# A change to a kernel

A Trainium2 kernel in Tile. Each change is traced through the code before it is run; then its result is given, and at the end why.

## The inputs

The reference program's inputs, by name, type and shape:

~~~text
L0_attn_x: float32 [4, 512, 128]
L0_attn_norm1_w: float32 [128]
L0_attn_norm2_w: float32 [128]
L0_attn_in_proj_w: float32 [640, 128]
L0_attn_out_proj_w: float32 [128, 128]
L0_attn_fc_w: float32 [512, 128]
L0_attn_proj_w: float32 [128, 512]
L0_ffn_w_up: float32 [512, 128]
L0_ffn_w_down: float32 [128, 512]
L1_attn_q_heads: float32 [128, 128]
L1_attn_k_heads: float32 [128, 128]
L1_attn_v_heads: float32 [128, 128]
L1_attn_output_proj: float32 [128, 128]
L1_ffn_router_w: float32 [128, 8]
L1_ffn_w1: float32 [8, 128, 512]
L1_ffn_b1: float32 [8, 512]
L1_ffn_w2: float32 [8, 512, 128]
L1_ffn_b2: float32 [8, 128]
L1_ffn_sw1: float32 [128, 512]
L1_ffn_sb1: float32 [512]
L1_ffn_sw2: float32 [512, 128]
L1_ffn_sb2: float32 [128]
L2_attn_W_qkv: float32 [128, 384]
L2_attn_b_qkv: float32 [384]
L2_attn_W_proj: float32 [128, 128]
L2_attn_b_proj: float32 [128]
L2_ffn_Win: float32 [128, 64]
L2_ffn_bin_: float32 [64]
L2_ffn_W1: float32 [64, 16]
L2_ffn_b1: float32 [64, 16]
L2_ffn_W2: float32 [64, 16]
L2_ffn_b2: float32 [64]
L2_ffn_Wout: float32 [64, 128]
L2_ffn_bout: float32 [128]
L3_attn_w_qkv: float32 [128, 384]
L3_attn_w_out: float32 [128, 128]
L3_attn_b_out: float32 [128]
L3_attn_void_q: float32 [1, 16, 1, 8]
L3_attn_void_k: float32 [1, 16, 1, 8]
L3_attn_void_v: float32 [1, 16, 1, 8]
L3_attn_attention_trace: float32 [16, 1, 1]
L3_attn_temperature_factor: float32 [16, 1, 1]
L3_ffn_ln_gamma: float32 [128]
L3_ffn_ln_beta: float32 [128]
L3_ffn_router_w: float32 [8, 128]
L3_ffn_gate_up_w: float32 [8, 512, 128]
L3_ffn_down_w: float32 [8, 128, 256]
~~~

## The kernel

This version passes the check below. Parts that the changes do not touch are left out, as marked.

~~~python
import math
from collections import deque
from contextlib import ExitStack
import numpy as np
import concourse.bass as bass
import concourse.tile as tile
from concourse import mybir
from concourse.masks import make_identity
from concourse._compat import with_exitstack
F32 = mybir.dt.float32
F32R = mybir.dt.float32r
BF16 = mybir.dt.bfloat16
I32 = mybir.dt.int32
AF = mybir.ActivationFunctionType
ALU = mybir.AluOpType
AX = mybir.AxisListType
P = 128
NB = 4
S = 512
NT = 4
H = 16
DK = 8
NE = 8
CAP = 640
NS = CAP // P
RES = float(1.0 / np.sqrt(2.0))
LN_EPS = 1e-5
F32EPS = float(np.finfo(np.float32).eps)
NEG = -1.0e30
_STAGES = 8
def _slopes(n):
    start = 2 ** (-(2 ** (-(math.log2(n) - 3))))
    return [start * start**i for i in range(n)]
SLOPES = _slopes(H)
SMALL = (
# ... lines 36 to 38 left out
CF = 860
CS = 220
CT = 430
LAT = 150
class Streams:
    def __init__(self):
        self.now = 0.0
        self.free = {"V": 0.0, "A": 0.0, "G": 0.0}
        self.live = []
        self.done = set()
        self.sem = {}
    def emit(self, pe, *chain, after=0.0):
        t = max(self.now, after)
        if pe:
            self.now = t = t + pe
        for e, ns in chain:
            t = self.free[e] = max(self.free[e], t + LAT) + ns
        return t + LAT
    def add(self, prio, gen, key=None):
        self.live.append([prio, len(self.live), gen, key, 0.0])
    def ready(self, w):
        if w is None:
            return True
        if isinstance(w, (int, float)):
            return w <= self.now
        if isinstance(w, tuple) and w[0] == "sem":
            return self.sem.get(w[1], 0) > 0
        return w in self.done
    def run(self):
        while self.live:
            c = [s for s in self.live if self.ready(s[4])]
            if not c:
                ts = [s[4] for s in self.live if isinstance(s[4], (int, float))]
                assert ts, [(s[3], s[4]) for s in self.live]
                self.now = min(ts)
                continue
            s = min(c, key=lambda v: (v[0], v[1]))
            try:
                s[4] = next(s[2])
            except StopIteration:
                self.live.remove(s)
                self.done.add(s[3])
    def acquire(self, name):
        yield ("sem", name)
        self.sem[name] -= 1
    def release(self, name):
        self.sem[name] += 1
@with_exitstack
def seq_kernel(ctx: ExitStack, tc: tile.TileContext, A: dict, out: bass.AP):
    nc = tc.nc
    ctx.enter_context(nc.allow_low_precision(reason="float32r operands are exact splits"))
    cp = ctx.enter_context(tc.tile_pool(name="cp", bufs=1))
    wp = ctx.enter_context(tc.tile_pool(name="wp", bufs=2))
    ps = ctx.enter_context(tc.tile_pool(name="ps", bufs=4, space=bass.MemoryType.PSUM))
    dp = ctx.enter_context(tc.tile_pool(name="dp", bufs=1, space=bass.MemoryType.DRAM))
    def const(shape, name, dt=F32):
        return cp.tile(shape, dt, tag=name, name=name)
    BUFS = dict(
# ... lines 97 to 100 left out
    SAME = dict(
# ... lines 102 to 110 left out
    def work(shape, tag, dt=F32, bufs=None):
        tag = SAME.get(tag, tag)
        if alt[0] is not None and tag in ALT:
            v = ALT[tag].popleft()
            ALT[tag].append(v)
            n = int(np.prod(shape[1:]))
            v = v[:, :n]
            return v if len(shape) == 2 else v.rearrange("p (a b) -> p a b", a=shape[1]) if len(shape) == 3 else v.rearrange("p (a b c) -> p a b c", a=shape[1], b=shape[2])
        return wp.tile(shape, dt, tag=tag, name=tag, bufs=BUFS.get(tag, bufs or 2))
    def psA():
        return ps.tile([P, 512], F32, tag="A", name="psA", bufs=5)
    def psB():
        return ps.tile([P, 512], F32, tag="B", name="psB", bufs=3)
    S_ = Streams()
    emit = S_.emit
    V, SC, G, T = nc.vector, nc.scalar, nc.gpsimd, nc.tensor
    def wload(layer):
        t = work([P, 4, P], "wq")
        nc.sync.dma_start(t, A[layer + "_w"].rearrange("p (i d) -> p i d", i=4))
        return {k: t[:, i, :] for i, k in enumerate("qkvo")}
    X = {}
# ... lines 132 to 136 left out
        X[b] = work([P, NT, P], "xt")
# ... lines 138 to 158 left out
    AW = {"c": l1w}
# ... lines 160 to 174 left out
    G.iota(iota_s, pattern=[[1, P]], base=0, channel_multiplier=0, allow_small_or_imprecise_dtypes=True)
    iota_h = const([P, 40], "iota_h")
    G.iota(iota_h, pattern=[[P, 40]], base=0, channel_multiplier=0, allow_small_or_imprecise_dtypes=True)
# ... lines 178 to 180 left out
    QS = [const([P, 4, 512], f"QS{i}", F32R) for i in range(2)]
    KS = const([P, 4, 512], "KS", F32R)
    VW = H * 9 + 24
    VA = [const([P, NT, VW], f"VA{i}") for i in range(2)]
    ZK, zc = [], [0]
    def zk_new():
        z = work([P, 4, 512], "zk", dt=F32R)
        G.memset(z.bitcast(F32), 0.0)
        ZK.append(z)
        emit(0, ("G", 1900))
# ... lines 191 to 201 left out
        V.tensor_scalar(mo_sb2, mo_sb2, 2.0, None, op0=ALU.mult)
# ... lines 203 to 212 left out
    def rpow(dst, src, mul, add, n):
        G.tensor_scalar(dst, src, mul, add, op0=ALU.mult, op1=ALU.add)
        G.tensor_tensor(dst, dst, mhalf[:, :n], op=ALU.pow)
    def rsqrt(x, n, tag):
# ... lines 217 to 220 left out
        V.tensor_scalar(yi, xi, 1, None, op0=ALU.logical_shift_right)
# ... lines 222 to 227 left out
        return y
    def layernorm(r, dst=None):
        st = work([P, NT, 6], "ln_st")
        mv = work([P, NT, 2], "ln_mv")
        rs = work([P, NT], "ln_rs")
        for t in range(NT):
            V.bn_stats(st[:, t, :], r[:, t, :])
        for t in range(NT):
            V.bn_aggr(mv[:, t, :], st[:, t, :])
        rpow(rs, mv[:, :, 1], 1.0, LN_EPS, NT)
        dst = r if dst is None else dst
        for t in range(NT):
            V.tensor_scalar(dst[:, t, :], r[:, t, :], mv[:, t, 0:1], rs[:, t : t + 1], op0=ALU.subtract, op1=ALU.mult)
        return dst
    def transpose4(src):
        pt = psA()
        for t in range(NT):
            T.transpose(pt[:, t * P : (t + 1) * P], src[:, t, :], ident)
        return pt
    def toT(src, tag="xT"):
        pt = transpose4(src)
        xT = work([P, 512], tag)
        SC.copy(xT, pt)
        return xT
    def sumsq(x):
        ss = work([P, NT], "ss")
        scr = work([P, P], "sq_scr")
        for t in range(NT):
            V.tensor_tensor_reduce(scr, x[:, t, :], x[:, t, :], 1.0, 0.0, ALU.mult, ALU.add, ss[:, t : t + 1])
        return ss
    def scaled_tok(x, r, eng):
        xs = work([P, NT, P], "xs")
        for t in range(NT):
            eng.tensor_scalar(xs[:, t, :], x[:, t, :], r[:, t : t + 1], None, op0=ALU.mult)
        return xs
    def mm_tok(lhs_list, rhs_list, pt=None):
        pt = psA() if pt is None else pt
        v = pt.rearrange("p (t d) -> p t d", t=NT)
        n = len(lhs_list)
        for t in range(NT):
            for c in range(n):
                T.matmul(v[:, t, :], lhs_list[c][:, t * P : (t + 1) * P], rhs_list[c], start=(c == 0), stop=(c == n - 1))
        return v
    def acc_tok(v, lhs, rhs, first, last):
        for t in range(NT):
            T.matmul(v[:, t, :], lhs[:, t * P : (t + 1) * P], rhs, start=(first and t == 0), stop=(last and t == NT - 1))
    def psT():
        return psA().rearrange("p (t d) -> p t d", t=NT)
    LNC = (("V", 1100), ("G", 1250), ("V", 1000))
    def rmsT(x, nw):
        ss = sumsq(x)
        r = work([P, NT], "rms_r")
        rpow(r, ss, 1.0 / 128, 1e-6, NT)
        xs = scaled_tok(x, r, V)
        yield emit(0, ("V", 800), ("G", 1250), ("V", 800))
        pt = transpose4(xs)
        hT = work([P, 512], "hT")
        SC.activation(hT, pt, AF.Copy, scale=nw[:, 0:1])
        yield emit(CT, ("A", 571))
        return hT
    def l0_attn(b):
        x = X[b]
        h1 = yield from rmsT(x, n1)
        def proj(i):
            pt = psA()
            T.matmul(pt, w_in[:, i * P : (i + 1) * P], h1, start=True, stop=True)
            return pt
# ... lines 295 to 304 left out
        SC.activation(ta, pa, AF.Tanh, bias=1.0, scale=0.5)
        V.tensor_scalar(ta, ta, 0.2, 0.999, op0=ALU.max, op1=ALU.min)
        a = ta
        V.tensor_scalar(a, ta, 0.5, 0.5, op0=ALU.mult, op1=ALU.add)
        t1 = emit(CF, ("A", 478), ("V", 335), ("V", 335))
        yield tq
        pm = psA()
        pmv = pm[:, : NT * H].rearrange("p (t h) -> p t h", t=NT)
        for t in range(NT):
            T.matmul(pmv[:, t, :], q2[:, t * P : (t + 1) * P], hsel, start=True, stop=True)
        rq = work([P, NT * H], "rq")
        V.tensor_scalar(rq, pm[:, : NT * H], 1.0 / DK, F32EPS, op0=ALU.mult, op1=ALU.add)
        rq = rsqrt(rq, NT * H, "rq")
        rqx = work([P, NT, H, DK], "rqx")
        V.tensor_copy(rqx, rq.rearrange("p (t h) -> p t h", t=NT).unsqueeze(3).to_broadcast([P, NT, H, DK]))
        tr = emit(CT, ("V", 3300))
        yield
        pk = proj(1)
        kt = work([P, 512], "kt")
        SC.activation(kt, pk, AF.Tanh)
        emit(CF, ("A", 478))
        yield
        pv = proj(2)
        vs = work([P, 512], "vs")
        SC.copy(vs, pv)
        V.tensor_tensor(kt, pv, kt, op=ALU.mult)
        G.tensor_copy(d1.rearrange("p (c s) -> p c s", s=64)[:, :, 0:1], a.rearrange("p (c s) -> p c s", s=64)[:, :, 0:1])
        pre = work([P, 512], "pre")
        V.tensor_tensor_scan(pre, a, d1, 1.0, ALU.mult, ALU.max)
        V.tensor_scalar(pre, pre, 1e6, 1.0, op0=ALU.mult, op1=ALU.min)
        V.tensor_tensor(kt, kt, pre, op=ALU.mult)
        mem = pre
        V.tensor_tensor_scan(mem, a, kt, 0.0, ALU.mult, ALU.add)
        emit(CF, ("A", 478), ("V", 2700), after=t1)
        yield
        pg = proj(4)
        tg = work([P, 512], "tg")
        SC.activation(tg, pg, AF.Tanh, scale=0.5)
        G.tensor_tensor(kt, tg, vs, op=ALU.mult)
        G.tensor_tensor(kt, vs, kt, op=ALU.subtract)
        V.scalar_tensor_tensor(mem, tg, 1.0, mem, op0=ALU.add, op1=ALU.mult)
        emit(CF, ("A", 478), ("V", 602))
        yield tr
        pr = transpose4(rqx.rearrange("p t h d -> p t (h d)"))
        V.tensor_tensor(qs, pr, qs, op=ALU.mult)
        V.tensor_tensor(qs, qs, mem, op=ALU.mult)
        V.tensor_tensor(qs, qs, kt, op=ALU.add)
        yield emit(CT, ("V", 1800))
        po = mm_tok([qs], [w_o])
        x1 = work([P, NT, P], "x1")
        V.scalar_tensor_tensor(x1, po, 0.5 * RES, x, op0=ALU.mult, op1=ALU.add)
        emit(CF, ("V", 602))
        h2 = yield from rmsT(x1, n2)
        G.tensor_tensor(x, x1, x, op=ALU.add)
        yield from S_.acquire("acc")
        pm2 = psT()
        prev = None
        for c in range(5):
            if c < 4:
                ph = psA()
                T.matmul(ph, w_fc[:, c * P : (c + 1) * P], h2, start=True, stop=True)
                hid = work([P, 512], "hc")
                SC.activation(hid, ph, AF.Tanh, scale=0.5)
                V.scalar_tensor_tensor(hid, hid, 1.0, ph, op0=ALU.add, op1=ALU.mult)
                t = emit(CF, ("A", 478), ("V", 602))
                yield tp if c else None
            if c:
                acc_tok(pm2, prev, w_pr[:, c - 1, :], c == 1, c == 4)
                emit(CF)
                yield t if c == 4 else None
            prev, tp = hid, t
        V.scalar_tensor_tensor(x, pm2, 0.5 * RES, x, op0=ALU.mult, op1=ALU.add)
        X[b] = layernorm(x)
        S_.release("acc")
        yield emit(0, ("V", 602), *LNC)
    def ternary(raw, w):
        n = 512
        red = work([P, 1], "t_red")
        V.tensor_reduce(red, raw, axis=AX.X, op=ALU.add, apply_absolute_value=True)
        pt = psA()
        T.matmul(pt[:, 0:1], onesq, red, start=True, stop=True)
        thr = work([P, 2], "t_thr")
        V.tensor_scalar(thr[:, 0:1], pt[:, 0:1], 0.5 / (P * n), None, op0=ALU.mult)
        V.tensor_scalar(thr[:, 1:2], pt[:, 0:1], -0.5 / (P * n), None, op0=ALU.mult)
        tp = work([P, n], "t_pos")
        V.tensor_scalar(tp, raw, thr[:, 0:1], None, op0=ALU.is_gt)
        V.scalar_tensor_tensor(w, raw, thr[:, 1:2], tp, op0=ALU.is_lt, op1=ALU.subtract)
        V.tensor_scalar(w, w, -1.0, None, op0=ALU.mult)
    def inv_rms(dst, ss, n):
        G.tensor_scalar(dst, ss, 1.0 / n, None, op0=ALU.mult)
        G.tensor_tensor(dst, dst, phalf, op=ALU.pow)
        G.tensor_scalar(dst, dst, 1e-8, None, op0=ALU.add)
        G.tensor_tensor(dst, dst, mone, op=ALU.pow)
    TW = {}
    def l0_ffn(b):
        if not TW:
            tw = work([P, 1156], "tern")
            ternary(up_raw, tw[:, :512])
            ternary(dn_raw, tw[:, 512:1024])
            TW.update(up=tw[:, :512], dn=tw[:, 512:1024].rearrange("p (c d) -> p c d", c=4))
            emit(0, ("V", 4500))
        x = X[b]
        ss = sumsq(x)
        r = work([P, NT], "rms_r")
        inv_rms(r, ss, 128)
        xs = scaled_tok(x, r, V)
        yield emit(0, ("V", 800), ("G", 2500), ("V", 800))
        xnT = toT(xs, tag="hT")
        yield emit(CT, ("A", 478))
        yield from S_.acquire("acc")
        po = psT()
        prev = None
        sqs = []
        for c in range(5):
            if c < 4:
                ph = psA()
                T.matmul(ph, TW["up"][:, c * P : (c + 1) * P], xnT, start=True, stop=True)
                hid = work([P, 512], "hc")
                SC.activation(hid, ph, AF.Gelu)
                sq = work([P, 512], f"gsq{c}")
                SC.activation(sq, hid, AF.Square)
                sqs.append(sq)
                t = emit(CF, ("A", 478), ("A", 478))
                yield tp if c else None
            if c:
                acc_tok(po, prev, TW["dn"][:, c - 1, :], c == 1, c == 4)
                emit(CF)
                yield t if c == 4 else None
            prev, tp = hid, t
        psv = psA()[:, 0:4]
        for t in range(NT):
            for c in range(4):
# ... lines 437 to 441 left out
        for t in range(NT):
            V.scalar_tensor_tensor(x[:, t, :], po[:, t, :], r2[:, t : t + 1], x[:, t, :], op0=ALU.mult, op1=ALU.add)
        X[b] = layernorm(x)
        S_.release("acc")
        yield emit(500, ("V", 100), ("G", 2500), ("V", 900), *LNC)
    PB, AT, ST = {}, {}, {}
    def attn_prep(b, kind, si, kfree):
        w = AW[kind]
        st = AT[b, kind] = {"si": si}
        xT = toT(X[b])
        yield emit(CT, ("A", 478))
        qs = QS[si]
        nc.sync.dma_start(qs[3 : 3 + 16 * 7 + 1 : 16].bitcast(F32), rows[64:72].unsqueeze(1).to_broadcast([8, 4, 512]).bitcast(F32))
        for nm, dst, order3 in (("q", qs, (0, 0, 1)), ("k", KS, (0, 1, 0))):
            pp = psA()
            T.matmul(pp, w[nm], xT, start=True, stop=True)
            hi = work([P, 512], "hi", dt=F32R)
            lo = work([P, 512], "lo", dt=F32R)
            if kind == "a":
                bias = (l2bq if nm == "q" else l2bk)[:, 0:1]
                SC.activation(hi, pp, AF.Identity, bias=bias)
                V.scalar_tensor_tensor(lo, pp, bias, hi.bitcast(F32), op0=ALU.add, op1=ALU.subtract)
            else:
                SC.copy(hi, pp)
                V.tensor_tensor(lo, pp, hi.bitcast(F32), op=ALU.subtract)
            tq = emit(CF, ("A", 520), ("V", 602))
            if kind == "v" and nm == "q":
                yield tq
                pvd = psA()
                pvv = pvd[:, : NT * H].rearrange("p (t h) -> p t h", t=NT)
                for t in range(NT):
# ... lines 473 to 481 left out
            for s_, i in enumerate(order3):
                nc.sync.dma_start(dst[s_ : s_ + 125 : 4].bitcast(F32), (hi, lo)[i].bitcast(F32))
            yield emit(0) + 2500 if nm == "q" else None
        st["kt"] = emit(0) + 2800
        va = VA[si]
        vah = va[:, :, : H * 9].rearrange("p t (h c) -> p t h c", c=9)
        pv = psT()
        for t in range(NT):
            T.matmul(pv[:, t, :], xT[:, t * P : (t + 1) * P], w["v"], start=True, stop=True)
        pvh = pv.rearrange("p t (h d) -> p t h d", d=DK)
        if kind == "a":
            V.tensor_tensor(vah[:, :, :, 0:DK], pvh, PB["l2bv"].rearrange("p (h d) -> p h d", d=DK).unsqueeze(1).to_broadcast([P, NT, H, DK]), op=ALU.add)
        else:
            V.tensor_copy(vah[:, :, :, 0:DK], pvh)
        emit(CF, ("V", 602))
        yield
    def keys_alone(b, kind, g):
        zk = ZK[zc[0] % 3]
        zc[0] += 1
        for i in range(4):
            nc.sync.dma_start(zk[32 * i : 32 * i + 32, i, :].bitcast(F32), KS[32 * i : 32 * i + 32, g, :].bitcast(F32))
        AT[b, kind]["zk", g] = zk
        AT[b, kind]["zt", g] = emit(0) + 3500
    MT, ET = [], []
    def attn_max(b, kind, g):
# ... lines 507 to 510 left out
        for qt in range(NT):
            N = (qt + 1) * P if kind == "c" else 512
            for i in range(4):
                pS = psA()
                T.matmul(pS[:, :N], qs[:, g, qt * P : (qt + 1) * P], zk[:, i, :N], start=True, stop=True)
                if kind == "v":
                    V.tensor_reduce(m[:, qt, i : i + 1], pS, axis=AX.X, op=ALU.max)
# ... lines 518 to 522 left out
        if kind == "v":
# ... lines 524 to 527 left out
            V.tensor_tensor(pvs, sv, m, op=ALU.subtract)
            SC.activation(pvoid[:, :, g, :], pvs, AF.Exp)
        mm = work([P, NT, 8], "mm", dt=F32R)
        V.tensor_scalar(mm[:, :, 0:4], m, -1.0, None, op0=ALU.mult)
        V.scalar_tensor_tensor(mm[:, :, 4:8], m, -1.0, mm[:, :, 0:4].bitcast(F32), op0=ALU.mult, op1=ALU.subtract)
        yield emit(0, ("V", 300))
        pT = psA()
        for t in range(NT):
            T.transpose(pT[:8, t * P : (t + 1) * P], mm[:, t, :].bitcast(F32), ident)
        mT = work([8, 512], "mT", dt=F32R)
        SC.copy(mT, pT[:8])
        yield emit(CT, ("A", 478))
        for w_ in range(2):
            nc.sync.dma_start(qs[3 + 16 * w_ : 3 + 16 * w_ + 97 : 32, g, :].bitcast(F32), mT[4 * w_ : 4 * w_ + 4].bitcast(F32))
        ST["max", b, kind, g] = emit(0) + 2800
    def attn_exp(order):
        lag, pav = None, None
        units = [(b, kind, g, kt) for b, kind in order for g in range(4) for kt in range(NT)]
        def values(b, kind, g, kt, q0, pts, t):
# ... lines 547 to 549 left out
            if kt == 0:
                pav = psA()
            for i in range(4):
                h = 4 * i + g
                T.matmul(pav[32 * i : 32 * i + 32, q0:], va[:, kt, 9 * h : 9 * h + 32], pts[i // 2][:, i % 2, q0:], start=(kt == 0), stop=(kt == NT - 1))
            emit(920 * (512 - q0) / 512)
            if kt == NT - 1:
                av = work([P, 512], "av")
                SC.copy(av, pav)
                S_.add(0.5, attn_norm(b, kind, g, av, emit(0, ("A", 478))), ("norm", b, kind, g))
                S_.done.add(("expg", b, kind, g))
# ... lines 561 to 563 left out
        for b, kind, g, kt in units:
            if kt == 0:
                if lag is not None and ("max", b, kind, g) not in S_.done:
                    yield from values(*lag)
                    lag = None
# ... lines 569 to 577 left out
            for pr in range(2):
                pt = work([P, 2, 512], "pt")
                for jj in range(2):
                    i = 2 * pr + jj
                    h = 4 * i + g
                    pS = psB()
                    T.matmul(pS[:, q0:], zk[:, i, k1 : k1 + P], qs[:, g, q0:], start=True, stop=kind != "a")
                    if kind == "a":
                        T.matmul(pS[:, k1 : k1 + P], identb, adist, start=False, stop=True)
                    sc = {"c": 1.0 / math.sqrt(DK), "a": float(SLOPES[h]), "v": 1.0}[kind]
                    SC.activation(pt[:, jj, q0:], pS[:, q0:], AF.Exp, scale=sc)
                    t = emit(CS * (512 - q0) / 512, ("A", 70 + 0.83 * (512 - q0)))
                    ET.append(t)
# ... lines 591 to 599 left out
                yield ET[-3] - LAT if len(ET) > 2 else None
            if lag is not None:
                yield from values(*lag)
            lag = (b, kind, g, kt, q0, pts, t)
        yield from values(*lag)
    def attn_norm(b, kind, g, av, t):
        yield t
        st = AT[b, kind]
        ot = st["ot"]
        pq = psA()
        for t in range(NT):
            T.transpose(pq[:, t * P : (t + 1) * P], av[:, t * P : (t + 1) * P], ident)
# ... lines 612 to 630 left out
        )
        yield emit(CT, ("V", 650 if kind == "v" else 370))
    def attn_fin(b, kind):
        w = AW[kind]
        x, ot = X[b], AT[b, kind]["ot"]
        if kind != "c":
            bo = PB["l2bo" if kind == "a" else "l3bo"]
            G.tensor_tensor(x, x, bo.unsqueeze(1).to_broadcast([P, NT, P]), op=ALU.add)
        oT = toT(ot.rearrange("p t h d -> p t (h d)"), tag="oT")
        yield emit(CT, ("A", 478))
        po = mm_tok([oT], [w["o"]])
        V.tensor_tensor(x, po, x, op=ALU.add)
        X[b] = layernorm(x)
        yield emit(CF, ("V", 602), *LNC)
    def top1(dst, src, tmp, n):
        mx = work([P, n, 1], "t1_mx")
        V.tensor_reduce(mx, src, axis=AX.X, op=ALU.max)
        V.tensor_tensor(tmp, src, mx.to_broadcast([P, n, NE]), op=ALU.is_equal)
        V.tensor_tensor(tmp, tmp, ebase.unsqueeze(1).to_broadcast([P, n, NE]), op=ALU.mult)
        V.tensor_reduce(mx, tmp, axis=AX.X, op=ALU.max)
        V.tensor_tensor(dst, tmp, mx.to_broadcast([P, n, NE]), op=ALU.is_equal)
    def softmax_e(lg, n, eps=None):
        mx = work([P, n, 1], "t1_mx")
        V.tensor_reduce(mx, lg, axis=AX.X, op=ALU.max)
        V.tensor_tensor(lg, lg, mx.to_broadcast([P, n, NE]), op=ALU.subtract)
        SC.activation(lg, lg, AF.Exp)
        V.tensor_reduce(mx, lg, axis=AX.X, op=ALU.add)
        if eps:
            V.tensor_scalar(mx, mx, eps, None, op0=ALU.add)
        V.reciprocal(mx, mx)
        V.tensor_tensor(lg, lg, mx.to_broadcast([P, n, NE]), op=ALU.mult)
    NN = NB * NT
    J1, J3 = 2 * 2 * NT + NE - 1, 2 * NT + NE - 1
    lg = const([P, NN, NE], "lg")
    gm = const([P, NN, 2, NE], "gm")
    gr = const([P, NN + 1, 2, NE], "gr")
    V.memset(gr[:, 0], 0.0)
    gpos = const([P, NN, 2], "gpos")
    xd = [dp.tile([2 * S, P], F32, name=f"xd{p}") for p in range(NB // 2)]
    GT = {}
    def choices(m, g):
        tmp = work([P, NT, NE], "g_tmp", bufs=1)
        g2 = work([P, NT, NE], "g_g2", bufs=1)
        top1(m[:, :, 0], g, tmp, NT)
        V.tensor_tensor(g2, g, m[:, :, 0], op=ALU.mult)
        V.tensor_tensor(g2, g, g2, op=ALU.subtract)
        top1(m[:, :, 1], g2, tmp, NT)
    def pick(dst, m, v, tmp):
        V.tensor_tensor(tmp, m, v, op=ALU.mult)
        V.tensor_reduce(dst, tmp, axis=AX.X, op=ALU.add)
    def positions(m, r):
        pp = psA()[:, : NT * 2 * NE]
        T.matmul(pp, tri, m.rearrange("p t c e -> p (t c e)"), start=True, stop=False)
        T.matmul(pp, onesq, r.rearrange("p t c e -> p (t c e)"), start=False, stop=True)
        return pp.rearrange("p (t c e) -> p t c e", t=NT, c=2)
    def pack(m, pos, r0, r1, nt, J, nums, name):
        yield from S_.acquire("pack")
        pc = psA()[:, : 4 * NE].rearrange("p (a c e) -> p a c e", a=2, c=2)
        T.matmul(pc[:, 0], onesq, r0, start=True, stop=True)
        T.matmul(pc[:, 1], onesq, r1, start=True, stop=True)
        cnt = work([P, 2, 2, NE], "k_cnt", bufs=1)
        V.tensor_copy(cnt, pc)
# ... lines 693 to 699 left out
        V.tensor_reduce(tl, t16, axis=AX.X, op=ALU.add)
# ... lines 701 to 703 left out
        V.tensor_tensor(tl, cum, tl, op=ALU.subtract)
# ... lines 705 to 709 left out
        slot = work([P, nt, 2], "k_slot", bufs=1)
        for h in range(nt // NT):
            pick(slot[:, h * NT : (h + 1) * NT], m[:, h * NT : (h + 1) * NT], base.unsqueeze(1).to_broadcast([P, NT, 2, NE]), tmp)
        V.tensor_tensor(slot, slot, pos, op=ALU.add)
# ... lines 714 to 724 left out
        V.tensor_reduce(ej, tj, axis=AX.X, op=ALU.add)
# ... lines 726 to 728 left out
        K = 2 * NT
        yield emit(0, ("V", 2000))
        rows_ = []
        for h in range(nt // NT):
# ... lines 733 to 743 left out
            yield emit(0, ("V", 2000))
            pt = psA()[:, : 2 * J]
            for k in range(K):
                T.matmul(pt, ol[:, k], rhs[:, k].rearrange("p a c -> p (a c)"), start=(k == 0), stop=(k == K - 1))
# ... lines 748 to 755 left out
        V.scalar_tensor_tensor(tab, rw[:, J:], float(P), rw[:, :J], op0=ALU.mult, op1=ALU.add)
        GT[name] = (idx, tab, eix)
        S_.release("pack")
        yield emit(0, ("V", 300))
    def expert_tiles(name, src, nrows, wsrc, wlen, J, first, second):
        idx, tab, eix = GT[name]
        dst = dp.tile([J * P, P], F32, name="y_" + name)
        GT["y", name] = dst
        def fetch(j):
            xe = work([P, P], "me_x")
            we = work([P, 1156], "me_w")
            for t_, s_, n_, ix in ((xe, src, nrows, tab), (we[:, :wlen], wsrc, NE * P, eix)):
                G.indirect_dma_start(
                    out=t_, out_offset=None, in_=s_, in_offset=bass.IndirectOffsetOnAxis(ap=ix[:, j : j + 1], axis=0),
                    bounds_check=n_ - 1, oob_is_err=False,
                )
            return xe, we, emit(0, ("G", 2100)) + 3000
        yield from S_.acquire("moe")
        yield from S_.acquire("bulk")
        def tokens(xe, we, t):
            yield t
            pt = psA()
            T.transpose(pt[:, :P], xe, ident)
            xeT = work([P, P], "me_t")
            SC.copy(xeT, pt[:, :P])
            return xeT, we, emit(110, ("A", 200))
        q = deque(fetch(j) for j in range(2))
        cur = yield from tokens(*q.popleft())
        lag = None
        for j in range(J + 1):
            nxt = None
            if j < J:
                xeT, we, t = cur
                yield t
                nxt = (we, *first(j, we, xeT))
            if j + 1 < J:
                cur = yield from tokens(*q.popleft())
            if lag is not None:
                wl, hid, t = lag
                yield t
                py = psA()[:, :P]
                ye = work([P, P], "me_y")
                t = second(py, hid, wl, ye)
                if j + 2 <= J:
                    yield None
            if j + 2 < J:
                q.append(fetch(j + 2))
            if lag is not None:
                yield t
                nc.sync.dma_start(dst[(j - 1) * P : j * P], ye)
            lag = nxt
        S_.release("moe")
        S_.release("bulk")
        yield emit(0, ("A", 200)) + 2500
    def l1_first(j, we, xeT):
        ph = psA()
        for c in range(4):
            T.matmul(ph[:, c * P : (c + 1) * P], we[:, c * P : (c + 1) * P], xeT, start=True, stop=True)
        u = work([P, 4, P], "t0" if j % 2 else "t2")
        V.tensor_tensor(u, ph.rearrange("p (c s) -> p c s", c=4), we[:, 1024:1028].unsqueeze(2).to_broadcast([P, 4, P]), op=ALU.add)
        hid = work([P, 4, P], "t1" if j % 2 else "t3")
        SC.activation(hid, u, AF.Tanh, scale=0.5)
        V.scalar_tensor_tensor(hid, hid, 1.0, u, op0=ALU.add, op1=ALU.mult)
        return hid, emit(CF, ("V", 602), ("A", 478), ("V", 602))
    def l1_second(py, hid, we, ye):
        for c in range(4):
            T.matmul(py, hid[:, c], we[:, 512 + c * P : 512 + (c + 1) * P], start=(c == 0), stop=(c == 3))
        V.scalar_tensor_tensor(ye, py, 0.5, we[:, 1028:1156], op0=ALU.mult, op1=ALU.add)
        return emit(CF, ("V", 200))
    def l3_first(j, we, xeT):
        ph = psA()
        for c in range(4):
            T.matmul(ph[:, c * P : (c + 1) * P], we[:, c * P : (c + 1) * P], xeT, start=True, stop=True)
        hid = work([P, 4, P], "t1" if j % 2 else "t3")
        pg, pu = ph[:, :256].rearrange("p (c s) -> p c s", c=2), ph[:, 256:].rearrange("p (c s) -> p c s", c=2)
        SC.activation(hid[:, 2:4], pg, AF.Tanh, scale=0.5)
        V.scalar_tensor_tensor(hid[:, 2:4], hid[:, 2:4], 1.0, pg, op0=ALU.add, op1=ALU.mult)
        V.tensor_tensor(hid[:, 0:2], pu, hid[:, 2:4], op=ALU.mult)
        return hid, emit(CF, ("A", 280), ("V", 330), ("V", 330))
    def l3_second(py, hid, we, ye):
        for c in range(2):
            T.matmul(py, hid[:, c], we[:, 512 + c * P : 512 + (c + 1) * P], start=(c == 0), stop=(c == 1))
        SC.activation(ye, py, AF.Copy, scale=0.5)
        return emit(CF / 2, ("A", 200))
    def combine(b, name, t0, weight):
        x = X[b]
        idx = GT[name][0]
        for t in range(NT):
            for i in range(2):
                yg = work([P, P], "yg")
                G.indirect_dma_start(
                    out=yg, out_offset=None, in_=GT["y", name],
                    in_offset=bass.IndirectOffsetOnAxis(ap=idx[:, t0 + t, i : i + 1], axis=0),
                    bounds_check=GT["y", name].shape[0] - 1, oob_is_err=False,
                )
                if weight is None:
                    V.tensor_tensor(x[:, t, :], yg, x[:, t, :], op=ALU.add)
                else:
                    V.scalar_tensor_tensor(x[:, t, :], yg, weight[:, b * NT + t, i : i + 1], x[:, t, :], op0=ALU.mult, op1=ALU.add)
        t = emit(0, ("G", 8300)) + 2000
        yield t - 4000
        X[b] = layernorm(x)
        yield emit(0, *LNC, after=t)
    def route(b):
        x = X[b]
        nc.sync.dma_start(xd[b // 2][b % 2 * S : (b % 2 + 1) * S].rearrange("(t p) d -> p t d", p=P), x)
        xT = toT(x)
        yield emit(CT, ("A", 478))
        sl = slice(b * NT, (b + 1) * NT)
        pl = psA()
        pv = pl[:, : NT * NE].rearrange("p (t e) -> p t e", t=NT)
        for t in range(NT):
            T.matmul(pv[:, t, :], xT[:, t * P : (t + 1) * P], mo_r, start=True, stop=True)
        V.tensor_copy(lg[:, sl], pv)
        emit(200, ("V", 150))
        softmax_e(lg[:, sl], NT)
        choices(gm[:, sl], lg[:, sl])
        for n in range(b * NT, (b + 1) * NT):
            V.tensor_tensor(gr[:, n + 1], gr[:, n], gm[:, n], op=ALU.add)
# ... lines 875 to 878 left out
    def l1_pack(p):
        n0, n1 = p * 2 * NT, (p + 1) * 2 * NT
        return pack(gm[:, n0:n1], gpos[:, n0:n1], gr[:, n0], gr[:, n1], 2 * NT, J1, iota_s[:, : 2 * NT].unsqueeze(2).to_broadcast([P, 2 * NT, 2]), f"e{p}")
    def l1_experts(p):
        return expert_tiles(f"e{p}", xd[p], 2 * S, A["l1_ew"], 1156, J1, l1_first, l1_second)
    def weights():
        n = NN
        pp = psA()[:, :NE]
        T.matmul(pp, onesq, gr[:, n, 0], start=True, stop=True)
        n1 = work([P, NE], "g_n1", bufs=1)
        V.tensor_copy(n1, pp)
# ... lines 890 to 893 left out
        V.tensor_tensor(lim, lim, gpos, op=ALU.add)
        V.tensor_scalar(lim, lim, float(CAP), None, op0=ALU.is_lt)
        gs = const([P, n, 2], "gs")
        for c in range(2):
            pick(gs[:, :, c], gm[:, :, c], lg, tmp)
        V.tensor_tensor(gs, gs, lim, op=ALU.mult)
        den = work([P, n, 1], "g_den", bufs=1)
        V.tensor_tensor(den[:, :, 0], gs[:, :, 0], gs[:, :, 1], op=ALU.add)
        V.tensor_scalar(den, den, F32EPS, None, op0=ALU.max)
        V.reciprocal(den, den)
        V.tensor_tensor(gs, gs, den.to_broadcast([P, n, 2]), op=ALU.mult)
        GT.update(gs=gs)
        yield emit(0, ("V", 2500))
    SW = {}
    def shared(b):
        if not SW:
            sw = work([P, 8, P], "ph2")
            SW.update(w1=sw[:, 0:4].rearrange("p a b -> p (a b)"), w2=sw[:, 4:8])
            nc.sync.dma_start(SW["w1"], A["l1_sw1"])
            nc.sync.dma_start(SW["w2"], A["l1_sw2"])
            yield S_.now + 2500
        mo_sw1, mo_sw2 = SW["w1"], SW["w2"]
        x = X[b]
        yield from S_.acquire("bulk")
        xT = toT(x, tag="hT")
        yield emit(CT, ("A", 478))
        yield from S_.acquire("acc")
        v = psT()
        prev = None
        for c in range(5):
            if c < 4:
                ph = psA()
                T.matmul(ph, mo_sw1[:, c * P : (c + 1) * P], xT, start=True, stop=True)
                u = work([P, 512], "t0" if c % 2 else "t1")
                SC.activation(u, ph, AF.Identity, bias=mo_sb1[:, c : c + 1])
                hid = work([P, 512], "hc")
                SC.activation(hid, u, AF.Tanh, scale=0.5)
                V.scalar_tensor_tensor(hid, hid, 1.0, u, op0=ALU.add, op1=ALU.mult)
                t = emit(CF, ("A", 571), ("A", 478), ("V", 602))
                yield tp if c else None
            if c:
                acc_tok(v, prev, mo_sw2[:, c - 1, :], c == 1, False)
                emit(CF)
                yield t if c == 4 else None
            prev, tp = hid, t
        for t in range(NT):
            T.matmul(v[:, t, :], onesq[0:1], mo_sb2, start=False, stop=(t == NT - 1))
        V.scalar_tensor_tensor(x, v, 0.05, x, op0=ALU.mult, op1=ALU.add)
        S_.release("acc")
        S_.release("bulk")
        yield emit(CF, ("V", 602))
    def l2_ffn(b):
        x = X[b]
        yield from S_.acquire("bulk")
        xT = toT(x, tag="t5")
        yield emit(CT, ("A", 478))
        pS = psA()
        T.matmul(pS, PB["f2_win"], xT, start=True, stop=True)
        s_ = work([P, 512], "s2")
        SC.activation(s_, pS, AF.Identity, bias=f2_bin[:, 0:1])
        yield emit(CF, ("A", 571))
        yield from S_.acquire("acc")
        v = psT()
        for p_ in range(8):
            h = work([P, 512], f"f2h{p_}")
            V.tensor_scalar(h, s_, f2_w1[:, p_ : p_ + 1], PB["nb1"][:, p_ : p_ + 1], op0=ALU.mult, op1=ALU.max)
            yield emit(0, ("V", 400))
            for t in range(NT):
                T.matmul(v[:, t, :], h[:, t * P : (t + 1) * P], PB["wfold"][:, p_, :], start=(p_ == 0 and t == 0), stop=False)
            emit(CF)
        for t in range(NT):
            T.matmul(v[:, t, :], onesq[0:1], PB["cvec"], start=False, stop=(t == NT - 1))
        V.tensor_tensor(x, v, x, op=ALU.add)
        X[b] = layernorm(x)
        S_.release("acc")
        S_.release("bulk")
        yield emit(CF, ("V", 602), *LNC)
    def l3_gate(b):
        x = X[b]
        yield from S_.acquire("gate")
        xf = layernorm(x, dst=work([P, NT, P], "xt"))
        V.tensor_tensor(xf, xf, PB["f3_g"].unsqueeze(1).to_broadcast([P, NT, P]), op=ALU.mult)
        V.tensor_tensor(xf, xf, PB["f3_b"].unsqueeze(1).to_broadcast([P, NT, P]), op=ALU.add)
        G.tensor_tensor(x, x, x, op=ALU.add)
        yield emit(0, *LNC, ("V", 1200))
        xfT = toT(xf)
        yield emit(CT, ("A", 478))
        pl = psA()
        pv = pl[:, : NT * NE].rearrange("p (t e) -> p t e", t=NT)
        for t in range(NT):
            T.matmul(pv[:, t, :], xfT[:, t * P : (t + 1) * P], f3_r, start=True, stop=True)
        lg = work([P, NT, NE], "lg3")
        V.tensor_scalar(lg, pv, -10000.0, 10000.0, op0=ALU.max, op1=ALU.min)
        emit(200, ("V", 150))
        softmax_e(lg, NT, eps=1e-8)
        V.tensor_scalar(lg, lg, 1e-8, 1.0, op0=ALU.max, op1=ALU.min)
        m = work([P, NT, 2, NE], "g3_m")
        choices(m, lg)
        r = work([P, NT + 1, 2, NE], "g3_r")
        V.memset(r[:, 0], 0.0)
        for t in range(NT):
            V.tensor_tensor(r[:, t + 1], r[:, t], m[:, t], op=ALU.add)
        tmp = work([P, NT, 2, NE], "k_tmp")
        gs = work([P, NT, 2, 1], "g3_gs")
        for i in range(2):
            pick(gs[:, :, i, 0], m[:, :, i], lg, tmp[:, :, 0])
        yield emit(0, ("V", 200), ("A", 120), ("V", 4000))
        pp = positions(m, r[:, :NT])
        pos = work([P, NT, 2], "g3_pos")
        pick(pos, m, pp, tmp)
        emit(200, ("V", 300))
        xg = dp.tile([2 * S, P], F32, name=f"xg{b}")
        GT["xg", b] = xg
        for i in range(2):
            xs = work([P, NT, P], "xs")
            V.tensor_tensor(xs, xf, gs[:, :, i].to_broadcast([P, NT, P]), op=ALU.mult)
            nc.sync.dma_start(xg[i * S : (i + 1) * S].rearrange("(t p) d -> p t d", p=P), xs)
        emit(0, ("V", 1200))
        S_.release("gate")
        yield from pack(m, pos, r[:, 0], r[:, NT], NT, J3, iota_s[:, : 2 * NT].rearrange("p (c t) -> p t c", c=2), f"f{b}")
    def l3_experts(b):
        return expert_tiles(f"f{b}", GT["xg", b], 2 * S, A["l3_ew"], 768, J3, l3_first, l3_second)
    def fill(dst, part):
        nc.sync.dma_start(dst[3:128:4].bitcast(F32), rows[32 * part : 32 * part + 32].unsqueeze(1).to_broadcast([32, 4, 512]).bitcast(F32))
    def l2_begin():
        l2w = AW["a"] = wload("l2")
        V.reciprocal(slope_r, slope_r)
        V.tensor_scalar(slope_r, slope_r, 1.0 / math.sqrt(DK), None, op0=ALU.mult)
        V.tensor_tensor(l2bq, l2bq, slope_r, op=ALU.mult)
        sc = work([P, P], "sq_scr")
        nc.sync.dma_start(sc, A["c_slope"].rearrange("a b -> (a b)").partition_broadcast(P))
        V.reciprocal(sc, sc)
        V.scalar_tensor_tensor(l2w["q"], sc, 1.0 / math.sqrt(DK), l2w["q"], op0=ALU.mult, op1=ALU.mult)
        w0 = work([P, 2048], "ph8")
        for i, n in enumerate(("l2_bv", "l2_bo", "l2_win", "l2_wout", "l3_bo", "l3_vv", "l3_gamma", "l3_beta")):
            nc.sync.dma_start(w0[:, i * P : (i + 1) * P], A[n] if n in ("l2_win", "l2_wout") else A[n].partition_broadcast(P))
        nc.sync.dma_start(w0[:, 1024:1920], A["c_awin"])
        keys = ("l2bv", "l2bo", "f2_win", "f2_wout", "l3bo", "l3vv", "f3_g", "f3_b")
        PB.update({k: w0[:, i * P : (i + 1) * P] for i, k in enumerate(keys)}, awin=w0[:, 1024:1920])
    def l3_begin():
        w = AW["v"] = wload("l3")
        sc = work([P, 2, P], "xs")
        for i, n in enumerate(("l3_trace", "l3_temp")):
            nc.sync.dma_start(sc[:, i, :], A[n].rearrange("a b -> (a b)").partition_broadcast(P))
        tr, tf = sc[:, 0, :], sc[:, 1, :]
        V.scalar_tensor_tensor(tr, tr, -1.0, tr, op0=ALU.mult, op1=ALU.max)
        V.tensor_tensor(tr, tr, tf, op=ALU.mult)
        V.tensor_scalar(tr, tr, 1.0, 1.0, op0=ALU.add, op1=ALU.max)
# ... lines 1042 to 1047 left out
    def l2_fold():
# ... lines 1049 to 1053 left out
        yield emit(0, ("V", 1500))
        pc_ = psA()
        for p_ in range(8):
            T.matmul(pc_[0:1, :P], f2_b1[:, p_ : p_ + 1], wfold[:, p_, :], start=(p_ == 0), stop=False)
        T.matmul(pc_[0:1, :P], f2_b2, PB["f2_wout"][0:64, :], start=False, stop=True)
        cvec = work([1, P], "row1")
        bout = work([1, P], "bout")
        nc.sync.dma_start(bout, A["l2_bout"])
        V.tensor_tensor(cvec, pc_[0:1, :P], bout, op=ALU.add)
        PB.update(nb1=nb1, wfold=wfold, cvec=cvec)
        yield emit(CF, ("V", 200))
    N_ = _STAGES
    def fin(b):
        nc.sync.dma_start(out[b].rearrange("(t p) d -> p t d", p=P), X[b])
    def seq(*parts):
        for g in parts:
            if isinstance(g, tuple):
                yield g
            elif callable(g):
                r = g()
                if r is not None:
                    yield from r
            else:
                yield from g
# ... lines 1078 to 1092 left out
    def maxima(order):
        for b, kind in order:
            for g in range(4):
                yield ("zk", b, kind, g)
                yield from attn_max(b, kind, g)
                S_.done.add(("max", b, kind, g))
    def attentions(order, ready):
        for i, (b, kind) in enumerate(order):
            before = [("exps", *order[i - 2])] if i >= 2 else []
            kfree = ("zk", *order[i - 1], 3) if i else None
            def prepare(b=b, kind=kind, i=i):
                part = 1 if kind == "a" else 3
                def keys():
                    if kfree_[i]:
                        yield kfree_[i]
                    if kind != (order[i - 1][1] if i else last_kind[0]):
                        fill(KS, part)
                if kind != (order[i - 2][1] if i >= 2 else last_kind[0]):
                    fill(QS[i % 2], 0 if kind == "a" else 2)
                return attn_prep(b, kind, i % 2, keys)
            kfree_[i] = kfree
            S_.add(0, seq(*ready(b, kind), *before, prepare), ("prep", b, kind))
            S_.add(0.6, seq(*[("norm", b, kind, g) for g in range(4)], lambda b=b, kind=kind: attn_fin(b, kind)), ("fin", b, kind))
        S_.add(0, alone(order), ("alone", order[0]))
        S_.add(2, maxima(order), ("maxima", order[0]))
        S_.add(1, attn_exp(order), ("exponentials", order[0]))
    kfree_, last_kind = {}, [""]
    def l0(b):
        yield from l0_attn(b)
        if N_ >= 2:
            yield from l0_ffn(b)
    def in_turn(gen):
        yield from S_.acquire("bulk")
        yield from gen
        S_.release("bulk")
    def apart(gen):
        while True:
            alt[0] = True
            w = next(gen, "end")
            alt[0] = None
            if w == "end":
                return
            yield w
    S_.add(0, begin(), ("begin",))
    S_.sem.update(bulk=2, acc=2, moe=1, gate=1, pack=1)
    BS = range(NB)
    order = [(b, "c") for b in BS]
    if N_ >= 5:
        order += [(0, "a"), (1, "a"), (0, "v"), (2, "a"), (1, "v"), (3, "a"), (2, "v"), (3, "v")] if N_ >= 7 else [(b, "a") for b in BS]
    def ready(b, kind):
        if kind == "c":
            return [("l0", b)]
        return [("comb", b), ("l2w",)] if kind == "a" else [("f2", b), ("l3w",)]
    for b in BS:
        S_.add(3, apart(l0(b)) if b == 2 else in_turn(l0(b)), ("l0", b))
    attentions(order, ready)
    if N_ >= 4:
        for b in BS:
            S_.add(0.7, seq(("fin", b, "c"), lambda b=b: route(b)), ("route", b))
            S_.add(3, seq(("route", b), lambda b=b: shared(b)), ("sh", b))
        for p in range(NB // 2):
            rd = [("route", b) for b in (2 * p, 2 * p + 1)]
            S_.add(0.7, seq(*rd, lambda p=p: l1_pack(p)), ("pack", p))
            S_.add(2.5, seq(("pack", p), lambda p=p: l1_experts(p)), ("ex", p))
        S_.add(0.6, seq(*[("route", b) for b in BS], weights), ("weights",))
        for b in BS:
            S_.add(0.65, seq(("weights",), ("ex", b // 2), ("sh", b), lambda b=b: combine(b, f"e{b // 2}", b % 2 * NT, GT["gs"])), ("comb", b))
    if N_ >= 5:
        l0s = [("l0", b) for b in BS]
        S_.add(0.9, seq(*l0s, l2_begin), ("l2w",))
        S_.add(0.9, seq(("fin", NB - 1, "c"), l3_begin), ("l3w",))
        S_.add(0.9, seq(*[("sh", b) for b in BS], l2_fold), ("fold",))
    for b in BS:
        last = ("fin", b, "c") if N_ == 3 else ("comb", b) if N_ == 4 else ("fin", b, "a")
        if N_ >= 6:
            S_.add(0.8, seq(("fin", b, "a"), ("fold",), lambda b=b: l2_ffn(b)), ("f2", b))
            last = ("f2", b)
        if N_ >= 7:
            last = ("fin", b, "v")
        if N_ >= 8:
            S_.add(0.7, seq(("fin", b, "v"), lambda b=b: l3_gate(b)), ("gate3", b))
            S_.add(2.5, seq(("gate3", b), lambda b=b: l3_experts(b)), ("ex3", b))
            S_.add(0.65, seq(("ex3", b), lambda b=b: combine(b, f"f{b}", 0, None)), ("f3", b))
            last = ("f3", b)
        S_.add(0, seq(last, lambda b=b: fin(b)), ("out", b))
    S_.run()
def _layouts(i):
    c = np.ascontiguousarray
    f = lambda n: np.asarray(i[n])
    perm32 = np.array([(4 * a + g) * 8 + d for a in range(4) for d in range(8) for g in range(4)])
    col = lambda v: c(v.reshape(-1, 1))
    chunks = lambda w: c(w.reshape(-1, P, w.shape[1]).transpose(1, 0, 2))
    A = {"x": c(f("L0_attn_x"))}
    A["l0_in"] = c(f("L0_attn_in_proj_w").T)
    A["l0_n1"] = col(f("L0_attn_norm1_w"))
    A["l0_n2"] = col(f("L0_attn_norm2_w"))
    A["l0_out"] = c(f("L0_attn_out_proj_w").T)
    A["l0_fc"] = c(f("L0_attn_fc_w").T)
    A["l0_proj"] = chunks(f("L0_attn_proj_w").T)
    A["l0_up"] = c(f("L0_ffn_w_up").T)
    A["l0_down"] = chunks(f("L0_ffn_w_down").T)
    A["l1_q"] = c(f("L1_attn_q_heads").T[:, perm32])
    A["l1_k"] = c(f("L1_attn_k_heads").T[:, perm32])
    A["l1_v"] = c(f("L1_attn_v_heads").T)
    A["l1_o"] = c(f("L1_attn_output_proj").T)
    A["l1_router"] = c(f("L1_ffn_router_w"))
    w1 = f("L1_ffn_w1")
    w2 = f("L1_ffn_w2").reshape(8, 4, P, P).transpose(0, 2, 1, 3).reshape(8, P, 512)
    b1 = f("L1_ffn_b1").reshape(8, 4, P).transpose(0, 2, 1)
    b2 = np.broadcast_to(f("L1_ffn_b2")[:, None, :], (8, P, P))
    A["l1_ew"] = c(np.concatenate([w1, w2, b1, b2], 2).reshape(8 * P, 1156))
    A["l1_sw1"] = c(f("L1_ffn_sw1"))
    A["l1_sb1"] = c(f("L1_ffn_sb1").reshape(4, P).T)
    A["l1_sw2"] = chunks(f("L1_ffn_sw2"))
    A["l1_sb2"] = c(f("L1_ffn_sb2").reshape(1, P))
    wq = f("L2_attn_W_qkv")
    bq = f("L2_attn_b_qkv")
    A["l2_q"] = c(wq[:, :P][:, perm32])
    A["l2_k"] = c(wq[:, P : 2 * P][:, perm32])
    A["l2_v"] = c(wq[:, 2 * P :])
    A["l2_o"] = c(f("L2_attn_W_proj"))
    A["l2_bq"] = col(bq[:P][perm32])
    A["l2_bk"] = col(bq[P : 2 * P][perm32])
    A["l2_bv"] = c(bq[2 * P :])
    A["l2_bo"] = c(f("L2_attn_b_proj"))
    win = f("L2_ffn_Win")
    A["l2_win"] = c(np.concatenate([win, win], 1))
    A["l2_bin"] = col(np.concatenate([f("L2_ffn_bin_")] * 2))
    pair = lambda w: c(w.reshape(64, 8, 2).transpose(2, 0, 1).reshape(P, 8))
    A["l2_w1"] = pair(f("L2_ffn_W1"))
    A["l2_b1"] = pair(f("L2_ffn_b1"))
# ... lines 1224 to 1239 left out
    A["l3_router"] = c(f("L3_ffn_router_w").T)
    gu = f("L3_ffn_gate_up_w").transpose(0, 2, 1)
    dn = f("L3_ffn_down_w").transpose(0, 2, 1).reshape(8, 2, P, P).transpose(0, 2, 1, 3).reshape(8, P, 256)
    A["l3_ew"] = c(np.concatenate([gu, dn], 2).reshape(8 * P, 768))
    r = np.arange(P)
    z = np.float32
# ... lines 1246 to 1264 left out
    A["c_rows"] = np.concatenate([qb] * 4 + [kb] * 4 + [np.zeros((32, 512)), np.ones((32, 512))]).astype(z)
    cat = lambda ns: c(np.concatenate([A[n].reshape(P, -1) for n in ns], 1))
    A["l0_w"] = cat(("l0_in", "l0_fc", "l0_out", "l0_proj"))
    A["l0_tern"] = cat(("l0_up", "l0_down"))
# ... lines 1269 to 1275 left out
    used = set(small) - {"c_slope"} | set(gone)
    return {k: v for k, v in A.items() if k not in used}
def kernel(**inputs):
    import concourse.bacc as bacc
    from concourse.bass_utils import run_bass_kernel_spmd
    arrays = _layouts(inputs)
    nc = bacc.Bacc("TRN2", target_bir_lowering=False, num_devices=1)
    aps = {}
    feed = {}
    for name, a in arrays.items():
        feed[f"in_{name}_dram"] = a
        aps[name] = nc.dram_tensor(f"in_{name}_dram", a.shape, mybir.dt.from_np(a.dtype), kind="ExternalInput").ap()
    o = nc.dram_tensor("out_0_dram", (NB, S, P), F32, kind="ExternalOutput").ap()
    with tile.TileContext(nc, schedule_with_timeline_sim=True) as tc:
        seq_kernel(tc, aps, o)
    r = run_bass_kernel_spmd(nc, [feed], core_ids=[0])
    return r.results[0]["out_0_dram"]
~~~

## The check

Each version is built for the chip and then run in the instruction-level simulator with its race detector on. The run must end, and the outputs must be finite and agree with the reference within bounds. A version can fail by a data race, a semaphore race, a deadlock, NaN or inf, wrong values, a read of memory that it has not written, or a refusal by the build. The simulator fills memory that was never written with NaN and refuses most reads of bytes that still belong to an earlier tile. Tile gives a tile its slot at its first write; tiles of one tag take their slots in the order in which the code first writes them, while other ready work may be reordered; a deadlock over slots is found when the kernel is built.

## Change 1, to the kernel above

~~~diff
--- before.py
+++ after.py
@@ -968,7 +968,56 @@
         S_.release("acc")
         S_.release("bulk")
         yield emit(CF, ("V", 602), *LNC)
-    def l3_gate(b):
+    def l3_dense(b):
+        x = X[b]
+        xf, lg = GT["dense"]
+        yield from S_.acquire("bulk")
+        yield from S_.acquire("acc")
+        po = psT()
+        def tokens(e):
+            xe = work([P, NT, P], "xs")
+            for t in range(NT):
+                G.tensor_scalar(xe[:, t, :], xf[:, t, :], lg[:, t, e : e + 1], None, op0=ALU.mult)
+            return xe, emit(0, ("G", 800))
+        nxt = tokens(0)
+        prev = tp = None
+        for e in range(NE):
+            gu = work([P, 512], f"t{e % 2}")
+            nc.sync.dma_start(gu, A["l3_ew"][e * P : (e + 1) * P, :512])
+            dn = work([P, 256], f"t{2 + e % 2}")
+            nc.sync.dma_start(dn, A["l3_ew"][e * P : (e + 1) * P, 512:768])
+            xe, t = nxt
+            yield t
+            xeT = toT(xe, tag="hT")
+            t = emit(CT, ("A", 478))
+            if e + 1 < NE:
+                nxt = tokens(e + 1)
+            yield t
+            for c in range(2):
+                pg = psA()
+                T.matmul(pg, gu[:, c * P : (c + 1) * P], xeT, start=True, stop=True)
+                sg = work([P, 512], "t4")
+                SC.activation(sg, pg, AF.Silu)
+                emit(CF, ("A", 478))
+                pu = psA()
+                T.matmul(pu, gu[:, 256 + c * P : 256 + (c + 1) * P], xeT, start=True, stop=True)
+                hid = work([P, 512], "hc")
+                V.tensor_tensor(hid, pu, sg, op=ALU.mult)
+                t = emit(CF, ("V", 602))
+                yield tp
+                if prev is not None:
+                    acc_tok(po, *prev, False)
+                    emit(CF)
+                prev = (hid, dn[:, c * P : (c + 1) * P], e + c == 0)
+                tp = t
+        yield tp
+        acc_tok(po, *prev, True)
+        V.tensor_tensor(x, po, x, op=ALU.add)
+        X[b] = layernorm(x)
+        S_.release("acc")
+        S_.release("bulk")
+        yield emit(CF, ("V", 602), *LNC)
+    def l3_gate(b, dense):
         x = X[b]
         yield from S_.acquire("gate")
         xf = layernorm(x, dst=work([P, NT, P], "xt"))
@@ -989,6 +1038,13 @@
         V.tensor_scalar(lg, lg, 1e-8, 1.0, op0=ALU.max, op1=ALU.min)
         m = work([P, NT, 2, NE], "g3_m")
         choices(m, lg)
+        if dense:
+            V.tensor_tensor(m[:, :, 0], m[:, :, 0], m[:, :, 1], op=ALU.add)
+            V.tensor_tensor(lg, lg, m[:, :, 0], op=ALU.mult)
+            S_.release("gate")
+            yield emit(0, ("V", 200), ("A", 120), ("V", 4000))
+            GT["dense"] = xf, lg
+            return
         r = work([P, NT + 1, 2, NE], "g3_r")
         V.memset(r[:, 0], 0.0)
         for t in range(NT):
@@ -1170,9 +1226,12 @@
         if N_ >= 7:
             last = ("fin", b, "v")
         if N_ >= 8:
-            S_.add(0.7, seq(("fin", b, "v"), lambda b=b: l3_gate(b)), ("gate3", b))
-            S_.add(2.5, seq(("gate3", b), lambda b=b: l3_experts(b)), ("ex3", b))
-            S_.add(0.65, seq(("ex3", b), lambda b=b: combine(b, f"f{b}", 0, None)), ("f3", b))
+            S_.add(0.7, seq(("fin", b, "v"), lambda b=b: l3_gate(b, b == NB - 1)), ("gate3", b))
+            if b < NB - 1:
+                S_.add(2.5, seq(("gate3", b), lambda b=b: l3_experts(b)), ("ex3", b))
+                S_.add(0.65, seq(("ex3", b), lambda b=b: combine(b, f"f{b}", 0, None)), ("f3", b))
+            else:
+                S_.add(3, seq(("gate3", b), lambda b=b: l3_dense(b)), ("f3", b))
             last = ("f3", b)
         S_.add(0, seq(last, lambda b=b: fin(b)), ("out", b))
     S_.run()
~~~

### Trace

1. Hunks in order.
 - New generator `l3_dense(b)`: semaphores "bulk" and "acc"; one PSUM accumulator `po` (tag "A") plus `pg`, `pu` and a transpose bank per expert; SBUF tags "xs", "t0".."t3", "t4", "hc", "hT"; DMA reads of `A["l3_ew"]`.
 - `l3_gate(b, dense)`: a branch after `choices` that folds both choices into `m[:, :, 0]`, masks `lg`, releases "gate", sets `GT["dense"]` and returns.
 - Driver: batch 3 runs gate then `l3_dense` at priority 3, with key `("f3", 3)`; batches 0 to 2 keep pack, experts and combine.

2. Do the masked gates equal the old ones? `choices` gives `m[:, :, 0]` as one-hot of the best. `g2 = g - g*m0` zeroes that expert, and `lg` was clamped to at least 1e-8, so the second one-hot names another expert. The sum is a mask with two ones, and `lg * mask` holds the two values that `pick` used to extract. The in-place add reads and writes the same elements, with shape [P, 4, 8] on each side.

3. Does the dense sum equal the routed sum? The routed path scales tokens before the expert (`xs = xf * gs`), forms `(tanh(g/2)+1)*g*u = 2*silu(g)*u`, and halves it in `l3_second`. The new path scales by `lg[:, t, e]`, then takes `Silu` of the gate times up, with no factor. For a token that did not choose e, the row is zero, silu(0)*0 = 0, and nothing is added. `J3 = 2*NT + NE - 1 = 15` tiles cover the worst case, 7 full tiles plus 8 partial ones, so no routed token was dropped. The residual `x` was already doubled by `G.tensor_tensor(x, x, x)`, and both paths add onto that.

4. Layout of `l3_ew`: `gu` is 512 columns, `dn` 256, 768 in total. `l3_first` takes gate chunks at columns 0 and 128 and up chunks at 256 and 384; the new code takes `c*P` and `256 + c*P`. `l3_second` takes `512 + c*P`; the new `dn` starts at 512 and is sliced by `c*P`. Rows for e = 0 are 0:128, for e = 7 are 896:1024, the last of `8 * P`.

5. Accumulation by hand. `prev = (hid, dn slice, e + c == 0)` and `acc_tok(po, *prev, False)` expands to lhs, rhs, first, last.
 - e = 0, c = 0: `yield tp` with None, nothing accumulated.
 - e = 0, c = 1: (0,0) accumulates with start only at t = 0. That clears the bits of the whole 2 KiB bank, so t = 1..3 find clear bits and overwrite, as the Trainium skill's PSUM page describes.
 - e = 4, c = 0: chunk (3,1) is added; e + c is 4, no start.
 - After the loop (7,1) is added with stop. Sixteen chunks in all, each once.
 No other start hits the bank, since `po` owns its own 512-column fp32 tile. No reader touches it before the final add.

6. Operands. `pg` and `pu` are 128x512 fp32, one bank each. `V.tensor_tensor(hid, pu, sg)` has one PSUM input and one in SBUF. `V.tensor_tensor(x, po, x)` likewise. GpSimd reads `xf` and `lg`, both SBUF. `Silu` is a named ScalarE function in the Trainium skill; a third table set costs time only. Whether the simulator models it is not visible.

7. PSUM liveness in tag "A", 5 slots. `po` is held across yields, under "acc" (2). In each c step `pg` is consumed by the activation before `pu` is taken, and `pu` by the multiply before the yield. The transpose bank is consumed inside `toT`. Attention's `pav` is finished by then, since fin(3,"v") precedes this gate. The other late user, `expert_tiles`, writes and drains `ph`, `py` without a yield between. Five slots are enough.

8. SBUF liveness within the generator. `gu` for e is last read at (e, c=1), and the same tag returns at e+2. `dn` for e is last read when (e, 1) accumulates at (e+1, 0), before e+2's DMA. `xe` for e is transposed before `tokens(e+1)` is written. `sg` is read before the next one. `hc` has two live at a yield (`prev` and `hid`), the same count as `shared` and `l0_ffn`, each behind "acc". `hT` has one live, behind "bulk".

9. Can "t1"/"t3" deadlock against `l3_experts(2)`, whose `hid` stays live across yields? With "moe" at 1, one expert stream runs, holding at most one "t1" or "t3" tile of each; its next "t1" tile at j+2 comes after `second(j)`. The dense stream holds at most one `gu` in "t1" and one `dn` in "t3". That is two live in code order. The default is 2 slots, but `BUFS` and `SAME` are left out. In the kept code, `l1_first` holds its `hid` in "t1" across yields while `shared` writes "t1", so the tag already serves two streams under "bulk" = 2. On two slots no tile waits for a read behind it.

10. Does `xf` outlive its slot? It takes tag "xt", shared with the four `X[b]`, and now lives past `release("gate")`. A later gate's `xt` could wait on it. Order ends (2,"v"), (3,"v"); gates 0 to 2 have lower indexes at the same priority, fin 2 comes before fin 3, and "gate" is 1. So gate 3 is the last taker; no later `xt`, `lg3` or `g3_m` is printed.

11. Scheduler. `GT["dense"]` is set when the gate resumes after its yield, before it ends and `("gate3", 3)` becomes done; `l3_dense` starts only then. "bulk" then "acc" is the order that `shared` and `l2_ffn` take; experts take "moe" then "bulk" and never "acc". No cycle. Both are released before the last yield. `("f3", 3)` is what `("out", 3)` waits for.

12. Is there room for "t4"? No printed line names that tag apart from the new one, while "t5" is named. If it is new, it is 2 slots of 2 KiB, 4 KiB per partition. `BUFS` and `SAME` are left out and the total cannot be formed.

13. Weighing: arithmetic, layout, accumulation and liveness all close on printed lines. The riskiest new access is `gu`/`dn` in "t1"/"t3" beside the expert stream, closed by `moe=1` together with the two-live count, if two slots exist. Leftover doubt is space for "t4" and support for `Silu`. The forecast is that the version will pass.

Verdict before the run: it passes the check (chance of passing: 75 in 100).

### Result

The version passed the check.

## Why change 1 passed

A near version deadlocked:

~~~text
DeadlockException: Deadlock detected!
Tile me_w_13947 (needed by I-13948, InstDMACopy from kernel.py::985) is waiting for a slot of tag 'me_w' (without tag= or offset=, a tile's tag is its name) of pool 'wp' (bufs=3); all of that tag's slots are held by me_w_13807, me_w_13855, me_w_13924.
Tile me_x_14210 (needed by I-14214, InstDMACopy from kernel.py::768) is waiting for a slot of tag 'me_x' (without tag= or offset=, a tile's tag is its name) of pool 'wp' (bufs=3); all of that tag's slots are held by me_x_13923, me_x_14004, me_x_14107.
[cut]
~~~

From that version to this one (the hunks that bear on the fault; one other is left out):

~~~diff
--- before.py
+++ after.py
@@ -982,6 +983,8 @@
         prev = tp = None
         for e in range(NE):
-            we = work([P, 1156], "me_w")
-            nc.sync.dma_start(we[:, :768], A["l3_ew"][e * P : (e + 1) * P])
+            gu = work([P, 512], f"t{e % 2}")
+            nc.sync.dma_start(gu, A["l3_ew"][e * P : (e + 1) * P, :512])
+            dn = work([P, 256], f"t{2 + e % 2}")
+            nc.sync.dma_start(dn, A["l3_ew"][e * P : (e + 1) * P, 512:768])
             xe, t = nxt
             yield t
@@ -993,10 +996,10 @@
             for c in range(2):
                 pg = psA()
-                T.matmul(pg, we[:, c * P : (c + 1) * P], xeT, start=True, stop=True)
+                T.matmul(pg, gu[:, c * P : (c + 1) * P], xeT, start=True, stop=True)
                 sg = work([P, 512], "t4")
                 SC.activation(sg, pg, AF.Silu)
                 emit(CF, ("A", 478))
                 pu = psA()
-                T.matmul(pu, we[:, 256 + c * P : 256 + (c + 1) * P], xeT, start=True, stop=True)
+                T.matmul(pu, gu[:, 256 + c * P : 256 + (c + 1) * P], xeT, start=True, stop=True)
                 hid = work([P, 512], "hc")
                 V.tensor_tensor(hid, pu, sg, op=ALU.mult)
@@ -1006,5 +1009,5 @@
                     acc_tok(po, *prev, False)
                     emit(CF)
-                prev = (hid, we[:, 512 + c * P : 512 + (c + 1) * P], e + c == 0)
+                prev = (hid, dn[:, c * P : (c + 1) * P], e + c == 0)
                 tp = t
         yield tp
@@ -1041,5 +1044,5 @@
             S_.release("gate")
             yield emit(0, ("V", 200), ("A", 120), ("V", 4000))
-            yield from l3_dense(b, xf, lg)
+            GT["dense"] = xf, lg
             return
         r = work([P, NT + 1, 2, NE], "g3_r")
@@ -1225,9 +1228,10 @@
         if N_ >= 8:
             S_.add(0.7, seq(("fin", b, "v"), lambda b=b: l3_gate(b, b == NB - 1)), ("gate3", b))
-            last = ("gate3", b)
             if b < NB - 1:
                 S_.add(2.5, seq(("gate3", b), lambda b=b: l3_experts(b)), ("ex3", b))
                 S_.add(0.65, seq(("ex3", b), lambda b=b: combine(b, f"f{b}", 0, None)), ("f3", b))
-                last = ("f3", b)
+            else:
+                S_.add(3, seq(("gate3", b), lambda b=b: l3_dense(b)), ("f3", b))
+            last = ("f3", b)
         S_.add(0, seq(last, lambda b=b: fin(b)), ("out", b))
     S_.run()
~~~

The likeliest place to break was the slot order of the expert weights, where the dense stream shares tags with the expert stream. In `expert_tiles`, `fetch` writes `me_x` and `me_w` two tiles ahead, so several `me_w` slots stay held until `second` has read them.

The near version also took `we = work([P, 1156], "me_w")` and filled it with `nc.sync.dma_start`, the InstDMACopy in the message. Its tile me_w_13947 waits while me_w_13807, me_w_13855 and me_w_13924 hold all three slots; the expert stream's me_x_14210 waits behind three `me_x` tiles. The output is cut, so the closing link of the cycle is not shown; likely the waiting dense tile, which comes first in the order of its tag, blocks a later `me_w` fetch of the expert stream.

Here `gu` goes to `f"t{e % 2}"` and `dn` to `f"t{2 + e % 2}"`, so the dense stream takes no `me_w` slot. `gu` was last read at expert e before its tag returns at e+2, and `dn` early in e+1. The same diff also moves the dense pass out of the gate generator (priority 0.7) into its own at priority 3, through `GT["dense"]`. Two things changed together; the message names only `me_w` and `me_x`. The rule comes from the message: a tile waits until a slot of its tag is released.

On a chip. No chip run of this version is shown, and a pass in the simulator leaves that open.

The trace in hindsight. Step 9 comes nearest the cause: it tests the dense stream's tags against `l3_experts`, but it never considers `me_w`.

Step 7 is too narrow: "`expert_tiles`, writes and drains `ph`, `py` without a yield between" is right, yet it need not be the only other late user, since `l3_gate(2)` runs `pack`, which takes `psA` banks, after it has released "gate", and no printed line makes the dense pass wait for that. The printed lines of `pack` copy `pc` out before any yield; the readers of its `pt` are in left-out lines.

Step 9 is right in "holding at most one "t1" or "t3" tile of each": `first(j)` runs before `second(j-1)`, but j and j-1 differ in parity, so one of each is the true count; only its slot count rests on the left-out `BUFS` and `SAME`. Step 12 also rests on left-out lines; the pass settles space for "t4" and `Silu` in the simulator.

To carry over. When a second stream is added beside one that prefetches, check every tag they share for slots held across yields, and whether the new stream's first writes can fall between the other's fetch and use.
